# A change to a kernel

A Trainium2 kernel in raw Bass. Each change is traced through the code before it is run; then its result is given, and at the end why.

## The inputs

From the reference program:

~~~python
kernel_name = 'mk_adaln_attn_ffn_d2_seqx_r8_2a09cc'
~~~

The reference program's inputs, by name, type and shape:

~~~text
x: float32 [32, 32, 256]
itok_B_1_198: int32 [32]
itok_B_0_7: int32 [32]
cond_1: float32 [32, 1]
itok_Bx257_0_4111: int32 [32, 257]
itok_B_37_3939: int32 [32]
L0_cond_weights: float32 [200, 32, 32]
L0_attn_ln_g: float32 [256]
L0_attn_ln_b: float32 [256]
L0_attn_Wq: float32 [256, 256]
L0_attn_bq: float32 [256]
L0_attn_Wk: float32 [256, 256]
L0_attn_bk: float32 [256]
L0_attn_Wv: float32 [256, 256]
L0_attn_bv: float32 [256]
L0_attn_Wo: float32 [256, 256]
L0_attn_bo: float32 [256]
L0_cond2_Wg: float32 [256, 1024]
L0_cond2_Wu: float32 [256, 1024]
L0_cond2_Wd: float32 [1024, 256]
L0_cond2_Ag: float32 [8, 256, 16]
L0_cond2_Bg: float32 [8, 16, 1024]
L0_cond2_Au: float32 [8, 256, 16]
L0_cond2_Bu: float32 [8, 16, 1024]
L0_cond2_Ad: float32 [8, 1024, 16]
L0_cond2_Bd: float32 [8, 16, 256]
L0_ffn_w_gate: float32 [1024, 256]
L0_ffn_w_up: float32 [1024, 256]
L0_ffn_w_down: float32 [256, 1024]
L1_cond_Wq: float32 [256, 256]
L1_cond_Wk: float32 [256, 256]
L1_cond_Wv: float32 [256, 256]
L1_cond_Wo: float32 [256, 256]
L1_attn_Wq: float32 [256, 256]
L1_attn_Wk: float32 [256, 256]
L1_attn_Wv: float32 [256, 256]
L1_attn_Wo: float32 [256, 256]
L1_attn_bank_weights: float32 [16, 4]
L1_attn_memories: float32 [4, 16, 16, 16]
L1_attn_memory_norms: float32 [4, 16, 16]
L1_cond2_Wq: float32 [256, 256]
L1_cond2_Wk: float32 [128, 256]
L1_cond2_Wv: float32 [128, 256]
L1_cond2_Wo: float32 [256, 256]
L1_cond2_q_norm_scale: float32 [32]
L1_cond2_k_norm_scale: float32 [32]
L1_cond2_k_blocks: float32 [4112, 4, 16, 32]
L1_cond2_v_blocks: float32 [4112, 4, 16, 32]
L1_ffn_Wr: float32 [16, 256]
L1_ffn_bias: float32 [16]
L1_ffn_Wg: float32 [16, 256, 128]
L1_ffn_Wu: float32 [16, 256, 128]
L1_ffn_Wd: float32 [16, 128, 256]
L1_ffn_sWg: float32 [256, 128]
L1_ffn_sWu: float32 [256, 128]
L1_ffn_sWd: float32 [128, 256]
~~~

## The kernel

This version passes the check below. Parts that the changes do not touch are left out, as marked.

~~~python
import itertools
from contextlib import ExitStack
import numpy as np
import concourse.bass as bass
from concourse import mybir
F32 = mybir.dt.float32
F32R = mybir.dt.float32r
I32 = mybir.dt.int32
U32 = mybir.dt.uint32
ALU = mybir.AluOpType
ACT = mybir.ActivationFunctionType
AXX = mybir.AxisListType.X
P = 128
B, S, D = 32, 32, 256
# ... lines 15 to 22 left out
NE = 16
GRP, PHD = 4, 32
BLK, WIN, NSLOT = 16, 128, 257
NKEY = WIN + S
NU = (NKEY + BLK - 1) // BLK + 1
KVROWS = 16 * NSLOT * BLK
NGT = B + B * S // P
NWR = 3
# ... lines 31 to 36 left out
EARLY = ("ident", "ln_g", "ln_b", "adapter", "temp", "parity", "bq", "bk", "bo", "bk_parity")
NEG = -1.0e30
BIG = float(2 ** 17)
STEP = float(2 ** 100)
PI = float(np.pi)
def constants():
    p = np.arange(P)
    c = {}
    c["ident"] = np.eye(P, dtype=np.float32)
# ... lines 46 to 50 left out
    j = np.arange(NKEY)[None, :]
    t = (p % S)[:, None]
    c["band"] = np.where((j > t) & (j <= t + WIN), 0.0, NEG).astype(np.float32)
    c["jstep"] = np.broadcast_to(j.astype(np.float32) * np.float32(STEP), (P, NKEY))
# ... lines 55 to 67 left out
    c["jnum"] = np.broadcast_to(j.astype(np.float32), (P, NKEY))
# ... lines 69 to 77 left out
def chunks(w):
    k = w.shape[0] // P
# ... lines 80 to 82 left out
def layout(i):
# ... lines 84 to 108 left out
    for k in itertools.chain(EARLY, [k for k in small if k not in EARLY]):
        v = small[k]
        at[k] = (n, n + v.shape[1])
        n += v.shape[1]
# ... lines 113 to 129 left out
    ag, au, adn = [chunks(a.transpose(1, 0, 2).reshape(a.shape[1], -1)) for a in ad]
# ... lines 131 to 152 left out
    kv = [i["L1_cond2_" + n].transpose(0, 2, 1, 3).reshape(KVROWS, GRP * PHD) for n in ("k_blocks", "v_blocks")]
    f["cache"] = np.concatenate(kv, axis=1)
# ... lines 155 to 161 left out
def program(nc, small_at, x_tok_d, x_feat_d, mix_table, small_d, ints_d, wA_d, wB_d, wF_d, wG_d, wL_d, wP_d,
# ... lines 163 to 167 left out
    with ExitStack() as ctx:
        sems = {}
        def sem(name):
            if name not in sems:
                sems[name] = ctx.enter_context(nc.semaphore(name))
            return sems[name]
        def sb(name, cols, dt=F32):
            return ctx.enter_context(nc.sbuf_tensor(name, [P, cols], dt))
        small = sb("small", small_d.shape[1])
        ints = sb("ints", ints_d.shape[1], I32)
# ... lines 178 to 184 stand in the diff
        work = sb("work", 22016)
        work_at = nc.sbuf_base - 4 * work.shape[1]
        prep = sb("prep", 2048)
        prepi = sb("prepi", 640, I32)
        ps = ctx.enter_context(nc.psum_tensor("ps", [P, 8, 512], F32))
# ... lines 190 to 192 left out
        def cut(t, at, n):
            return t[:, at:at + n]
        ident = const("ident")
# ... lines 196 to 241 left out
        n_int = ints_d.shape[1] - NT - 1 - 2 * NT
        token_id = ints[:, n_int:n_int + 2 * NT]
        no_token = ints[:, n_int + 2 * NT:n_int + 2 * NT + 1]
        blank = cut(wmid, 5504, ROW)
# ... lines 246 to 262 left out
        class Attention:
            def __init__(self, inp, w_at, in_ready, load, biased, out_to):
                self.inp, self.in_ready, self.load, self.biased, self.out_to = inp, in_ready, load, biased, out_to
                w = cut(wmid, w_at, 2048).rearrange("p (m c o) -> p m c o", m=4, c=KC)
# ... lines 267 to 275 left out
            def tensor(self, pe):
# ... lines 277 to 283 left out
                def keys(q):
                    if q:
                        self.wait(pe, "k_kept", self.k_ops * q)
                    project(self.wk, q, K_BANK, "k_done")
# ... lines 288 to 300 left out
                def scores(q):
                    self.wait(pe, "k_kept", self.k_ops * (q + 1))
                    self.wait(pe, "q_kept", self.q_ops * (q + 1))
                    if q:
                        self.wait(pe, "scaled", 2 * q)
                    for g2 in range(2):
                        for c in range(KC):
                            for pr in range(4):
                                for j in range(4):
                                    t0 = (4 * (2 * q + g2) + j) * S
                                    mm = nc.tensor.matmul(
                                        ps[32 * j:32 * j + 32, pr, (2 * g2 + c) * 64:(2 * g2 + c + 1) * 64],
                                        qT[32 * pr:32 * pr + 32, c, t0:t0 + S], kpar[32 * pr:32 * pr + 32, c, :, t0:t0 + S],
                                        start=True, stop=True)
                    mm.then_inc(s("scores_done"), 1)
# ... lines 316 to 338 left out
                keys(0)
# ... lines 340 to 342 left out
                else:
                    keys(1)
                    self.first_wait(pe)
                    pe.wait_ge(sem(self.in_ready[0]), self.in_ready[1] + 4)
                scores(0)
                if self.second_input:
                    keys(1)
# ... lines 350 to 352 left out
                scores(1)
                keys(2)
                queries(2)
                value_rows(1)
                scores(2)
                weigh(0)
                keys(3)
# ... lines 360 to 364 left out
                scores(3)
# ... lines 366 to 456 left out
            def scalar(self, act):
# ... lines 458 to 480 left out
                def exponent(g):
# ... lines 482 to 484 left out
                    nc.scalar.activation(prob[g % 3], scor[:, g % 4, :], ACT.Exp).then_inc(s("exp_done"), 1)
                def place(g):
# ... lines 487 to 489 left out
                    for j in range(3):
                        q = slice(32 * j, 32 * j + 32)
                        nc.scalar.activation(pdiag[q, g % 2, :, q], scor[q, g % 4, :].rearrange("p (h k) -> p h k", h=NH),
                                             ACT.Copy).then_inc(s("placed"), 1)
                def keep_output(g):
                    self.wait(act, "pv_done", g + 1)
                    nc.scalar.activation(attT[:, :, g * P:(g + 1) * P],
                                         ps[:, O_BANK[g], 0:D].rearrange("p (c t) -> p c t", c=KC),
                                         ACT.Copy).then_inc(s("o_kept"), 1)
# ... lines 499 to 561 left out
        class Gated:
# ... lines 563 to 677 left out
            def x_split_scalar(self, act, n):
                h = slice(n * HALF, (n + 1) * HALF)
                for c in range(KC):
                    act.wait_ge(sem(self.in_ready[0]), self.in_ready[1] + 2 * n + c + 1)
                    nc.scalar.activation(self.xs[:, 0, c, h], self.source(n, c), ACT.Copy).then_inc(self.s("x_hi"), 1)
# ... lines 683 to 748 left out
            def split_down(self, act, k):
# ... lines 750 to 752 left out
                nc.scalar.activation(self.dns[:, k % 2, 0, 0:self.dn_cols], self.down[:, j, :], ACT.Copy).then_inc(s("dn_hi"), 1)
# ... lines 754 to 769 left out
            def scalar(self, act):
# ... lines 771 to 780 left out
                for i, (n, p) in enumerate(self.units):
# ... lines 782 to 791 left out
                    nc.scalar.activation(hs[:, i % 2, 0, :], hid[:, i % 3, :], ACT.Copy).then_inc(s("h_hi"), 1)
# ... lines 793 to 836 left out
        WT = 5
# ... lines 838 to 846 left out
        def prep_steps(dve):
            ts, tt, stt = nc.vector.tensor_scalar, nc.vector.tensor_tensor, nc.vector.scalar_tensor_tensor
# ... lines 849 to 889 left out
            for i in range(0, NGT, WT):
                shape = [P, WT, B * NWR]
                keys = key_row[:, i:i + WT].unsqueeze(2).to_broadcast(shape)
# ... lines 893 to 916 left out
            lim = float(np.nextafter(np.float32(np.pi), np.float32(0)))
# ... lines 918 to 928 left out
        def prep_schedule(first, later):
            counts, room, n = [], first, 0
            for k, (size, _) in enumerate(prep_steps(None)):
                if n and (room < size or k == N_SPREAD):
                    counts.append(n)
                    room, n = (first if len(counts) < UNITS else later), 0
                room, n = room - size, n + 1
            counts.append(n)
            assert sum(counts) == N_PREP and len(counts) < 2 * UNITS
# ... lines 938 to 940 left out
        assert SPREAD_UNIT < UNITS
        def prep_run(dve):
            steps = prep_steps(dve)
            done = [0]
            def run(n):
                for _ in range(n):
                    _, step = next(steps)
# ... lines 948 to 951 left out
                    step().then_inc(sem("prep_step"), 1)
                    done[0] += 1
            return run
        pairs = cut(wmid, 4096 + 1024, NH // 2 * 32).rearrange("p (i e) -> p i e", i=NH // 2)
        lin_wq = cut(wmid, 4096, 512).rearrange("p (c o) -> p c o", c=KC)
        lin_wo = cut(wmid, 4096 + 512, 512).rearrange("p (c o) -> p c o", c=KC)
        nrc = cut(wmid, 4096 + 1024 + NH // 2 * 32, KC * NBANK * NH).rearrange("p (c m) -> p c m", c=KC)
# ... lines 959 to 1069 left out
        def lin_coef(dve):
# ... lines 1071 to 1076 left out
            nc.vector.tensor_scalar(cactive, cactive, 1e-6, None, ALU.is_ge).then_inc(sem("lin_coef"), 1)
# ... lines 1078 to 1132 left out
        def lin_coef_scalar(act):
            nc.scalar.activation(rms[:, 8:12], rms[:, 8:12], ACT.Exp).then_inc(sem("lin_coef_exp"), 1)
            nc.scalar.activation(rms[:, 3:4], rms[:, 3:4], ACT.Exp).then_inc(sem("lin_coef_exp"), 1)
        def lin_first_scalar(act, c):
            act.wait_ge(sem("lin_neg"), c + 1)
            nc.scalar.activation(expo[:, c, :], neg[:, c, :], ACT.Exp).then_inc(sem("lin_exp"), 1)
        def lin_scalar(act):
            def keep_repeat(n, k):
                act.wait_ge(sem("lin_repeated"), 8 * n + k + 1)
                nc.scalar.activation(sig4[:, k, n * HALF:(n + 1) * HALF], ps[:, REP_BANK[k % 3], :], ACT.Copy)\
                    .then_inc(sem("lin_rep"), 1)
            def exponent(c):
# ... lines 1145 to 1147 left out
                nc.scalar.activation(expo[:, c, :], neg[:, c, :], ACT.Exp, scale=-1.0).then_inc(sem("lin_exp"), 1)
            def keep_memories(n):
                for c in range(KC):
                    act.wait_ge(sem("lin_mem"), 2 * n + c + 1)
                    nc.scalar.activation(comb[:, c, n * HALF:(n + 1) * HALF], ps[:, MEM_BANK[n][c], :],
                                         ACT.Copy).then_inc(sem("lin_comb"), 1)
# ... lines 1154 to 1168 left out
        kv = cut(wbig, 0, NGT * 256).rearrange("p (i f) -> p i f", i=NGT)
        raw_k = cut(wmid, 5120, 1024).rearrange("p (g k f) -> p g k f", g=NT, k=GRP)
        sqr_k = cut(wmid, 1024, 1024).rearrange("p (g k f) -> p g k f", g=NT, k=GRP)
        qtok = cut(wmid, 3072, 2048).rearrange("p (g f) -> p g f", g=NT)
        raw_q, sqr_q = (work[:, 0:8192].rearrange("p (n x) -> p n x", n=2)[:, :, i * 1024:(i + 1) * 1024]
                        .rearrange("p n (g k f) -> p n g k f", g=4, k=8) for i in range(2))
        turns_q = work[:, 0:8192].rearrange("p (n x) -> p n x", n=2)[:, :, 2048:4096] \
            .rearrange("p n (m g k f) -> p n m g k f", m=4, g=4, k=8)
        turns_k = cut(work, 6144, 1024).rearrange("p (m g k f) -> p m g k f", m=4, g=4, k=GRP)
        tables = cut(wmid, 0, 1024).rearrange("p (u m g f) -> p u m g f", u=2, m=4, g=NT)
        pT = cut(wmid, 0, 1024).rearrange("p (b a q) -> p b a q", b=4, a=2)
# ... lines 1180 to 1186 stand in the diff
        token_high = split_buf("token_rows_last", wbig_at, page_free + B // 4 * NKEY, P)
        token_r = [token_low[:, 0], token_low[:, 1], token_low[:, 2], token_high]
        assert page_free + B // 4 * NKEY + P <= wbig.shape[1]
        pst = small_buf(B * 6).rearrange("p (b x) -> p b x", b=B)
        oT = cut(wmid, 3072, 2048).rearrange("p (h t) -> p h t", h=2)
# ... lines 1192 to 1198 stand in the diff
        QT_BANK = ((0, 2), (6, 7))
        def half_of(name, n):
            u, heads, raw, sqr, turns = KIND[name]
            g = slice(4 * n, 4 * n + 4)
            ms = rms[:, 0:64] if name == "q" else rms[:, 64:96]
# ... lines 1204 to 1211 left out
        def make_tables(dve):
# ... lines 1213 to 1216 left out
            for u in (1, 0):
                for m, (w, at) in enumerate(((cosb, 0), (sinb, 16), (cosb, 16), (sinb, 0))):
                    nc.vector.tensor_tensor(tables[:, u, m], w, gsc[:, u:u + 1, at:at + 16].to_broadcast([P, NT, 16]),
# ... lines 1220 to 1224 left out
        def rotate(dve, name, n):
# ... lines 1226 to 1232 left out
            for m, f in enumerate((0, 16, 16, 0)):
                tt(turns[:, m], raw[:, :, :, f:f + 16], tab[:, m].unsqueeze(2).to_broadcast([P, 4, heads, 16]), ALU.mult)\
# ... lines 1235 to 1245 left out
            tt(o, o, ms.unsqueeze(3).to_broadcast([P, 4, heads, PHD]), ALU.mult).then_inc(sem("page_rot"), 1)
        def page_tensor(pe):
# ... lines 1248 to 1258 left out
            for c in range(KC):
                for k in range(KC):
                    tr = nc.tensor.transpose(ps[:, 4, c * D + k * P:c * D + (k + 1) * P], page_wo[:, k, c * P:(c + 1) * P], ident)
            tr.then_inc(sem("fold_turned"), 1)
# ... lines 1263 to 1275 left out
            for n in range(2):
                if n:
                    fold_shared()
                pe.wait_ge(sem("page_rot"), n + 3)
                pe.wait_ge(sem("page_v_raw"), 2)
                for hh in range(2):
                    for g in range(4 * n, 4 * n + 4):
                        tr = nc.tensor.transpose(ps[:, QT_BANK[n][hh], (g % 4) * P:(g % 4 + 1) * P],
                                                 qtok[:, g, hh * P:(hh + 1) * P], ident)
                    tr.then_inc(sem("page_qt"), 1)
            pe.wait_ge(sem("page_qm"), 8)
            pe.wait_ge(sem("page_table"), 10 + B // 4)
            pe.wait_ge(sem("page_token"), 2)
            def keys(q4):
# ... lines 1290 to 1306 stand in the diff
            def turn(b):
                pe.wait_ge(sem("page_norm"), 2 * (b + 1))
# ... lines 1309 to 1315 stand in the diff
                    pe.wait_ge(sem("page_lT"), q4)
                for a in range(2):
                    tr = nc.tensor.transpose(ps[:, 6, a * P:(a + 1) * P],
                                             plast[:, a, :, :].rearrange("p b j -> p (b j)"), ident)
                tr.then_inc(sem("page_lturned"), 1)
            def values(q4):
                pe.wait_ge(sem("page_lT"), q4 + 1)
# ... lines 1323 to 1326 left out
                for j in range(4):
                    for last in (True, False):
                        for g in range(GRP):
# ... lines 1330 to 1335 left out
                            else:
                                mm = nc.tensor.matmul(o, kv[:, 4 * q4 + j, P:2 * P][:, v], pT[:, j, g // 2, q],
                                                      start=False, stop=True)
                mm.then_inc(sem("page_pv"), 1)
            def logits(q4):
                pe.wait_ge(sem("page_o"), q4 + 1)
                for k in range(KC):
                    mm = nc.tensor.matmul(ps[:, LOGIT_BANK, D + q4 * NE:D + (q4 + 1) * NE], oT[:, k, q4 * P:(q4 + 1) * P],
                                          page_wo[:, k, D:D + NE], start=(k == 0), stop=(k == KC - 1))
                mm.then_inc(sem("route_logit"), 1)
# ... lines 1346 to 1354 stand in the diff
                    token_rows(pe, 0)
                if b == B - 2:
# ... lines 1357 to 1367 stand in the diff
                    values(b // 4 - 1)
                if b >= 4 and b % 4 == 3:
                    logits(b // 4 - 1)
            logits(B // 4 - 1)
            token_rows(pe, 2)
        def page_vector(dve):
            tt = nc.vector.tensor_tensor
            for name in ("k", "q"):
                for n in range(2):
                    rotate(dve, name, n)
            dve.wait_ge(sem("page_qt"), 3)
            for g in range(GRP):
                nc.vector.tensor_scalar(qmask[:, 16:32, g, 0, :], ps[:, QT_BANK[1][0], :].rearrange("p (b t) -> p b t", t=S),
# ... lines 1381 to 1387 stand in the diff
                nc.vector.reciprocal(pst[:, b, 4:6], pst[:, b, 2:4]).then_inc(sem("page_rec"), 1)
                dve.wait_ge(sem("page_rec"), b + 1)
# ... lines 1390 to 1396 stand in the diff
                dve.wait_ge(sem("page_turned"), b + 1)
                if b % 4 == 0 and b:
                    dve.wait_ge(sem("page_pv"), b // 4)
                nc.vector.tensor_copy(pT[:, b % 4], ps[:, 4 + b % 2, 0:2 * P].rearrange("p (a q) -> p a q", a=2))\
                    .then_inc(sem("page_pT"), 1)
            first = state["first_half"] = route_half(dve, 0)
            for b in range(B + 2):
                if b < B:
                    before(b)
                if 1 <= b <= B:
                    after(b - 1)
# ... lines 1408 to 1411 left out
        def page_scalar(act):
            def copies(name, n, bank, off):
# ... lines 1414 to 1416 left out
                nc.scalar.activation(raw.rearrange("p g k f -> p g (k f)"), got[:, :, 0:heads * PHD],
                                     ACT.Copy).then_inc(sem("page_raw"), 1)
# ... lines 1419 to 1421 left out
                if name == "k":
                    nc.scalar.activation(newkv[:, 4 * n:4 * n + 4, P:2 * P], got[:, :, P:2 * P],
                                         ACT.Copy).then_inc(sem("page_v_raw"), 1)
# ... lines 1425 to 1438 left out
            nc.scalar.activation(wo_turned.rearrange("p c k -> p (c k)"), ps[:, 4, :], ACT.Copy).then_inc(sem("fold_kept"), 1)
            act.wait_ge(sem("fold_done"), 2)
            nc.scalar.activation(page_wo[:, :, D:D + NE], ps[:, 5, 0:KC * NE].rearrange("p (k e) -> p k e", k=KC), ACT.Copy)\
                .then_inc(sem("fold_kept"), 1)
            def queries(n, hh, g):
                act.wait_ge(sem("page_qt"), 2 * n + hh + 1)
                nc.scalar.activation(qmask[:, 16 * n:16 * n + 16, g, hh, :],
                                     ps[:, QT_BANK[n][hh], :].rearrange("p (b t) -> p b t", t=S), ACT.Copy,
                                     scale=const("quad16")[:, g:g + 1]).then_inc(sem("page_qm"), 1)
            act.wait_ge(sem("page_rot"), 3)
# ... lines 1449 to 1453 left out
            def keep_last(q4):
# ... lines 1455 to 1457 left out
                nc.scalar.activation(plastT[:, q4 % 2], ps[:, 6, 0:2 * P].rearrange("p (a q) -> p a q", a=2),
                                     ACT.Copy).then_inc(sem("page_lT"), 1)
            def keep_output(q4):
                act.wait_ge(sem("page_pv"), q4 + 1)
                nc.scalar.activation(oT[:, :, q4 * P:(q4 + 1) * P].rearrange("p h (b t) -> p b h t", b=4),
                                     ps[:, 7, 0:256].rearrange("p (b h t) -> p b h t", b=4, h=2),
                                     ACT.Copy).then_inc(sem("page_o"), 1)
            def keep_keys(q4):
                kT = kTs[q4 % 2]
                act.wait_ge(sem("page_k"), q4 + 1)
                if q4 == 1:
                    act.wait_ge(sem("page_new"), 32)
                if q4 >= 2:
# ... lines 1471 to 1483 stand in the diff
            nc.scalar.activation(shared_gu, ps[:, 4, :], ACT.Copy).then_inc(sem("fold_kept"), 1)
            queries(1, 1, 0)
            queries(1, 1, 1)
            keep_keys(0)
            queries(1, 1, 2)
# ... lines 1489 to 1499 stand in the diff
                    keep_last(b // 4 - 1)
                if b == 20:
# ... lines 1502 to 1513 stand in the diff
                    keep_rows(act, 0)
            keep_last(B // 4 - 1)
            keep_output(B // 4 - 1)
        wr = wrt[:, :].rearrange("p (c e) -> p c e", c=KC)
# ... lines 1518 to 1525 left out
        def after(n, t=work, top=[r0 + 704]):
            top[0] += n
            return cut(t, top[0] - n, n)
        place = after(P).rearrange("p (g e) -> p g e", g=NT)
        own = after(P).rearrange("p (c g e) -> p c g e", c=2, g=4)
        before = after(P)
        placef = after(2 * NT).rearrange("p (c g) -> p c g", c=2)
        ebase, dbase, known, delta, second_at, second_delta = [after(NE) for _ in range(6)]
        tiles, ahead, upto = [[after(NE) for _ in range(2)] for _ in range(3)]
# ... lines 1535 to 1539 left out
        homes = [(wmid, 2048 + MOE_W * k) for k in range(5)] + [(wbig, 8000 + MOE_W * k) for k in range(2)]
# ... lines 1541 to 1547 left out
        y_tile = cut(work, 6656, 2048).rearrange("p (r f) -> p r f", r=8)
        o_at = 1024
        runs = [t.rearrange("p (r g e) -> p r g e", r=3, e=NE) for t in (cut(work, 0, 18 * NE), after(18 * NE))]
        ROUTE_BIASED, ROUTE_SHIFTED, ROUTE_UPTO = (8, 5), (14, 11), (23, 20)
        ROW_BANK = (0, 1, 4, 5)
# ... lines 1553 to 1561 stand in the diff
        jw = cut(work, o_at + 736, NOVER)
        chosen = cut(wbig, 0, 2 * T * D // P).rearrange("p (g c f) -> p g c f", g=NT, c=2)
        def token_rows(pe, g):
# ... lines 1565 to 1572 stand in the diff
            if g % 2 == 1:
                mm.then_inc(sem("rows_made"), 1)
        def count_ranks(pe, h):
            pe.wait_ge(sem(f"route_step{h}"), ROUTE_UPTO[h])
            if h == 0:
                pe.wait_ge(sem("page_kT"), 2 * (B // 4))
            first = runs[0][:, 2]
            nc.tensor.matmul(rank_of[h], before, runs[h][:, 0, 2:6], start=True, stop=False)
            nc.tensor.matmul(rank_of[h], const("ones"), runs[h][:, 2, 1:5], start=False, stop=True)
            if h == 1:
                nc.tensor.matmul(total_of[h], const("ones"), first[:, 5], start=True, stop=False)
            nc.tensor.matmul(total_of[h], const("ones"), runs[h][:, 2, 5], start=(h == 0), stop=True)\
# ... lines 1585 to 1591 left out
        def route_half(dve, h):
            tt, ts, stt = nc.vector.tensor_tensor, nc.vector.tensor_scalar, nc.vector.scalar_tensor_tensor
# ... lines 1594 to 1597 left out
            bc = lambda a: a.unsqueeze(2).to_broadcast([P, 4, NE])
            over_experts = lambda a: a.unsqueeze(1).to_broadcast([P, 4, NE])
            step = [4 * h]
            def done(ins):
                ins.then_inc(sem(f"route_step{h}"), 1)
                step[0] += 1
            def settled():
                dve.wait_ge(sem(f"route_step{h}"), step[0])
            if h == 0:
# ... lines 1607 to 1612 left out
                done(ts(ebase, e16, float(P), None, ALU.mult))
                yield
                done(ts(dbase, e16, -float(P), float(P * (NE - 1)), ALU.mult, ALU.add))
                yield
                done(tt(pairs_lt, e16.unsqueeze(1).to_broadcast([P, NE, NE]), e16.unsqueeze(2).to_broadcast([P, NE, NE]), ALU.is_lt))
                yield
                settled()
                done(ts(pairs_lt, pairs_lt, float(P), None, ALU.mult))
                yield
                yield
            if h == 0:
                dve.wait_ge(sem("route_exp"), 1)
            else:
                dve.wait_ge(sem("route_logit"), NT)
            source = logit[:, g] if h == 0 else ps[:, LOGIT_BANK, D + 64:D + P].rearrange("p (g e) -> p g e", g=4)
            done(tt(logit[:, g], source, over_experts(const("rbias")), ALU.add))
            assert step[0] == ROUTE_BIASED[h]
            yield
            settled()
# ... lines 1632 to 1635 left out
            settled()
            done(tt(prb[:, g], logit[:, g], bc(best[:, g, 0]), ALU.subtract))
            yield
            done(tt(rst[:, g, 0:2], best[:, g, 0:2], best[:, g, 0:1].to_broadcast([P, 4, 2]), ALU.subtract))
            assert step[0] == ROUTE_SHIFTED[h]
# ... lines 1641 to 1645 left out
            settled()
            done(nc.vector.tensor_copy(bidx[:, g], bidxu[:, g]))
            yield
            settled()
            done(tt(pick[:, :, g], e16.unsqueeze(1).unsqueeze(1).to_broadcast([P, 2, 4, NE]),
                    bidx[:, g, 0:2].rearrange("p g c -> p c g").unsqueeze(3).to_broadcast([P, 2, 4, NE]), ALU.is_equal))
# ... lines 1652 to 1654 left out
            settled()
            done(tt(runs[h][:, 0, 2:6], pick[:, 0, g], pick[:, 1, g], ALU.add))
            yield
            settled()
            done(tt(runs[h][:, 1, 2:6], runs[h][:, 0, 2:6], runs[h][:, 0, 1:5], ALU.add))
            yield
            settled()
            done(tt(runs[h][:, 2, 2:6], runs[h][:, 1, 2:6], runs[h][:, 1, 0:4], ALU.add))
            assert step[0] == ROUTE_UPTO[h]
            yield
            if h == 0:
                settled()
                done(nc.vector.tensor_copy(runs[1][:, :, 1], runs[0][:, 2, 5].unsqueeze(1).to_broadcast([P, 3, NE])))
            dve.wait_ge(sem("route_exp"), 2 * h + 3)
            done(reduce(rst[:, g, 2], prb[:, g], AXX, ALU.add))
            yield
            settled()
            done(stt(rst[:, g, 3], rst[:, g, 2], 1e-9, rst[:, g, 0], ALU.mult, ALU.add))
            yield
            settled()
            done(tt(rst[:, g, 3], rst[:, g, 3], rst[:, g, 1], ALU.add))
            yield
            settled()
            done(nc.vector.reciprocal(rst[:, g, 4], rst[:, g, 3]))
            yield
            if h == 0:
                yield
            if h == 1:
                settled()
                done(tt(rows_both[:, :, g, D], rst[:, g, 0:2].rearrange("p g c -> p c g"),
# ... lines 1685 to 1707 stand in the diff
                done(tt(place[:, g], place[:, g], over, ALU.add))
            yield
            settled()
            if h == 0:
                done(tt(delta, ahead[0], dbase, ALU.add))
                yield
                done(stt(upto[0], tiles[0], float(P), ahead[0], ALU.mult, ALU.add))
                yield
# ... lines 1716 to 1723 stand in the diff
                done(tt(place[:, g], place[:, g], over, ALU.add))
                yield
            else:
                done(tt(second_delta, ahead[1], known, ALU.subtract))
                settled()
                done(tt(later, later, over_experts(second_delta), ALU.mult))
                settled()
                done(tt(place[:, g], place[:, g], later, ALU.add))
            settled()
            done(tt(own, place[:, g].unsqueeze(1).to_broadcast([P, 2, 4, NE]), pick[:, :, g], ALU.mult))
            yield
            settled()
            done(reduce(placef[:, :, g], own, AXX, ALU.add))
            yield
            settled()
            nc.vector.tensor_copy(placei[:, :, g], placef[:, :, g]).then_inc(sem("route_place"), 1)
            state["route_step"] = step[0]
# ... lines 1741 to 1751 left out
        def over_vector(dve):
            tt, ts = nc.vector.tensor_tensor, nc.vector.tensor_scalar
            step = [state["route_step"]]
            def link(ins):
                ins.then_inc(sem("route_step1"), 1)
                step[0] += 1
                dve.wait_ge(sem("route_step1"), step[0])
            by_tile = lambda a: a.unsqueeze(1).to_broadcast([P, NOVER, NE])
            number = ebase[:, 0:NOVER].unsqueeze(2).to_broadcast([P, NOVER, NE])
            link(tt(tiles[1], tiles[1], tiles[0], ALU.subtract))
            link(nc.vector.scalar_tensor_tensor(ahead[1], ahead[1], upto[0][:, NE - 1:NE], ahead[0], ALU.add, ALU.subtract))
            link(nc.vector.scalar_tensor_tensor(upto[1], tiles[1], float(P), ahead[1], ALU.mult, ALU.add))
# ... lines 1764 to 1773 left out
            link(ts(jw, jw, float(P), const("slot_at"), ALU.mult, ALU.add))
# ... lines 1775 to 1780 left out
        def experts_tensor(pe):
            def turn(t):
# ... lines 1783 to 1785 left out
                for k in range(KC):
                    tr = nc.tensor.transpose(ps[:, 6 + t % 2, k * P:(k + 1) * P], tile_x(t)[:, k * P:(k + 1) * P], ident)
                tr.then_inc(sem("tile_turned"), 1)
# ... lines 1789 to 1815 left out
            for q in range(4):
                pe.wait_ge(sem("chosen_sum"), q + 1)
                for k in range(KC):
                    for g in (2 * q, 2 * q + 1):
                        tr = nc.tensor.transpose(ps[:, 2 * q + k, (g % 2) * P:(g % 2 + 1) * P], chosen[:, g, 0, k * P:(k + 1) * P],
                                                 ident)
                tr.then_inc(sem("chosen_turned"), 1)
# ... lines 1823 to 1849 left out
        def experts_scalar(act):
            for t in range(N_TILE + 1):
# ... lines 1852 to 1856 left out
                if t >= 1:
# ... lines 1858 to 1863 left out
                    nc.scalar.activation(y_tile[:, u % 8, :], ps[:, 4 + u % 2, 0:D], ACT.Copy, scale=tile_x(u)[:, D:D + 1])\
# ... lines 1865 to 1884 left out
        def route_exponents(act, h):
            g = slice(4 * h, 4 * h + 4)
            act.wait_ge(sem(f"route_step{h}"), ROUTE_SHIFTED[h])
            nc.scalar.activation(prb[:, g], prb[:, g], ACT.Exp).then_inc(sem("route_exp"), 1)
            nc.scalar.activation(rst[:, g, 0:2], rst[:, g, 0:2], ACT.Exp).then_inc(sem("route_exp"), 1)
        def keep_rows(act, b):
            act.wait_ge(sem("rows_made"), b + 1)
            for c in range(2):
                nc.scalar.activation(rows_of[c][:, 2 * b:2 * b + 2, 0:D],
                                     ps[:, ROW_BANK[b], :].rearrange("p (g f) -> p g f", g=2), ACT.Copy)\
# ... lines 1895 to 1913 left out
        wguB, wdB = weights(wF_d.shape[1], (2 * KC, HID), (HID // P, D))
# ... lines 1915 to 1924 left out
        def prep_tensor(pe, i):
# ... lines 1926 to 1928 left out
            nc.tensor.transpose(ps[:, 3, 0:B], krow[:, 0:P], ident[0:B, 0:B])
# ... lines 1930 to 1943 left out
        def cached_rows(pool, i):
# ... lines 1945 to 1947 left out
            for t in range(i * B // UNITS, (i + 1) * B // UNITS):
                gather(kv[:, t, :], cache, key_rowi[:, t:t + 1]).then_inc(sem("cached"), 16)
# ... lines 1950 to 1955 left out
        SHARED_BANK, SUM_BANK = ((7, LOGIT_BANK), (3, 2)), ((0, 1), (4, 5))
        def shared_tensor(pe):
            gu = shared_gu.rearrange("p (k m j) -> p k m j", k=KC, m=2)
            def gate_up(n):
                for m in range(2):
                    if SHARED_BANK[n][m] == LOGIT_BANK:
# ... lines 1962 to 1979 left out
        def shared_vector(dve):
            over = over_vector(dve)
            next(over)
            next(over)
# ... lines 1984 to 2003 left out
        def _(sp):
# ... lines 2005 to 2007 left out
            for pair in range(NT // 2):
                sp.wait_ge(sem(f"mix_gather{pair}"), 32)
                if pair == 1:
                    sp.dma_start(wmid[:, 0:2048], wA_d).then_inc(sem("ld_wA"), 16)
# ... lines 2012 to 2020 left out
            sp.dma_start(wbig[:, n:n + wG_d.shape[1]], wG_d).then_inc(sem("ld_wG"), 16)
            sp.dma_start(wmid[:, 2048:4096], wB_d).then_inc(sem("ld_late"), 16)
            sp.dma_start(wmid[:, 4096:4096 + wL_d.shape[1]], wL_d).then_inc(sem("ld_late"), 16)
            sp.dma_start(wrt[:, :], wR_d).then_inc(sem("ld_late"), 16)
            sp.wait_ge(sem("att_out"), ATT_TOTAL["out"])
            sp.dma_start(sorted_d.rearrange("(t p) f -> p t f", p=P),
                         blank.unsqueeze(1).to_broadcast([P, N_TILE, ROW])).then_inc(sem("sorted_blank"), 16)
# ... lines 2028 to 2030 left out
            for n in range(2):
                sp.wait_ge(sem("page_rot"), n + 1)
# ... lines 2033 to 2064 left out
        def _(pool):
# ... lines 2066 to 2085 left out
            pool.wait_ge(sem("page_rot"), 2)
            for n, t in enumerate(order):
# ... lines 2088 to 2090 left out
                gather(kv[:, t, :], new_kv, new_rowi[:, t:t + 1], T - 1).then_inc(sem(f"overlay{q4 % 4}"), 16)
# ... lines 2092 to 2095 left out
        def _(act):
            act.wait_ge(sem("masks"), 1)
            z = zeros.unsqueeze(1).to_broadcast([P, 8, 512])
            nc.scalar.activation(vpar.rearrange("p g a h d -> p g (a h d)"), z, ACT.Copy).then_inc(sem("zeroed"), 1)
# ... lines 2100 to 2172 left out
        def _(pe):
# ... lines 2174 to 2181 left out
            def mix_turn(h):
                for c in range(KC):
                    for g in range(4 * h, 4 * h + 4):
                        pe.wait_ge(sem("mix_norm"), g + 1)
                        tr = nc.tensor.transpose(ps[:, 4 + 2 * c + h, (g % 4) * P:(g % 4 + 1) * P],
                                                 xn_tok[:, g, c * P:(c + 1) * P], ident)
                    tr.then_inc(sem("mix_turned"), 1)
# ... lines 2189 to 2218 left out
~~~

## The check

Each version is built for the chip and then run in the instruction-level simulator with its race detector on. The run must end, and the outputs must be finite and agree with the reference within bounds. A version can fail by a data race, a semaphore race, a deadlock, NaN or inf, wrong values, a read of memory that it has not written, or a refusal by the build. The simulator fills memory that was never written with NaN and refuses most reads of bytes that still belong to an earlier tile.

## Change 1, to the kernel above

~~~diff
--- before.py
+++ after.py
@@ -178,7 +178,7 @@
         xT = sb("xT", KC * T)[:, :].rearrange("p (c t) -> p c t", c=KC)
         wbig = sb("wbig", wF_d.shape[1] + wG_d.shape[1])
         wbig_at = nc.sbuf_base - 4 * wbig.shape[1]
-        wmid = sb("wmid", max(wA_d.shape[1] + wB_d.shape[1] + wL_d.shape[1], 6272))
+        wmid = sb("wmid", max(wA_d.shape[1] + wB_d.shape[1] + wL_d.shape[1], 6400))
         wmid_at = nc.sbuf_base - 4 * wmid.shape[1]
         wpage = wbig[:, MOE_COLS:MOE_COLS + wP_d.shape[1]]
         wrt = sb("wrt", wR_d.shape[1])
@@ -1180,7 +1180,7 @@
         plast = cut(wmid, 1024, 256).rearrange("p (a b j) -> p a b j", a=2, b=4)
         plastT = cut(wmid, 1280, 512).rearrange("p (r a q) -> p r a q", r=2, a=2)
         vlast = cut(wmid, 1792, 1024).rearrange("p (r b f) -> p r b f", r=2, b=4)
-        pex = cut(wmid, 5120, 960).rearrange("p (r a j) -> p r a j", r=3, a=2)
+        pex = cut(wmid, 5120, 1280).rearrange("p (r a j) -> p r a j", r=4, a=2)
         page_free = MOE_COLS + wP_d.shape[1]
         masks = split_buf("masks", wbig_at, page_free, B // 4 * NKEY).rearrange("p (q j) -> p q j", q=B // 4)
         token_low = split_buf("token_rows", work_at, 10880, 3 * P).rearrange("p (j q) -> p j q", j=3)
@@ -1192,7 +1192,8 @@
         page_w = cut(wpage, 0, 1024).rearrange("p (c o) -> p c o", c=KC)
         page_wo = cut(wpage, 1024, KC * (D + NE)).rearrange("p (c o) -> p c o", c=KC)
         wo_turned = cut(wmid, 2048, 512).rearrange("p (c k) -> p c k", c=KC)
-        LOGIT_BANK = 6
+        LOGIT_BANK, NEW_AT = 6, D + P
+        SCORE_BANK = (1, 2, 3)
         gsc = small_buf(KC * PHD).rearrange("p (a f) -> p a f", a=2)
         KIND = dict(q=(0, 8, raw_q, sqr_q, turns_q), k=(1, GRP, raw_k, sqr_k, turns_k))
         KV_AT, Q_AT = 0, 4
@@ -1290,17 +1291,24 @@
                 pe.wait_ge(sem(f"overlay{q4 % 4}"), 16 * 5 * (q4 // 4 + 1))
                 if q4:
                     pe.wait_ge(sem("page_kT"), 2 * q4)
+                if q4 == 1:
+                    pe.wait_ge(sem("page_qm"), 12)
+                    pe.wait_ge(sem("page_rot"), 8)
+                if q4 >= 2:
+                    pe.wait_ge(sem("page_lT"), q4 - 1)
+                if q4 == 6:
+                    pe.wait_ge(sem("route_exp"), 1)
                 for j in range(4):
                     nc.tensor.transpose(ps[:, 0, j * P:(j + 1) * P], kv[:, 4 * q4 + j, 0:P], ident)
-                nc.tensor.transpose(ps[:, 1, 0:P], kv[:, B + q4, 0:P], ident).then_inc(sem("page_k"), 1)
+                nc.tensor.transpose(ps[:, LOGIT_BANK if q4 else 5, NEW_AT:NEW_AT + P], kv[:, B + q4, 0:P], ident).then_inc(sem("page_k"), 1)
             def scores(b):
                 pe.wait_ge(sem("page_kT"), 2 * (b // 4) + 2)
-                if b >= 2:
-                    pe.wait_ge(sem("page_exp"), 2 * b - 2)
-                nc.tensor.matmul(ps[:, 2 + b % 2, 0:2 * NKEY].rearrange("p (a j) -> p a j", a=2), token_r[b % 4],
+                if b >= 3:
+                    pe.wait_ge(sem("page_exp"), 2 * b - 4)
+                nc.tensor.matmul(ps[:, SCORE_BANK[b % 3], 0:2 * NKEY].rearrange("p (a j) -> p a j", a=2), token_r[b % 4],
                                  masks[:, b // 4, :].unsqueeze(1).to_broadcast([P, 2, NKEY]), start=True, stop=False)
                 for a in range(2):
-                    mm = nc.tensor.matmul(ps[:, 2 + b % 2, a * NKEY:(a + 1) * NKEY],
+                    mm = nc.tensor.matmul(ps[:, SCORE_BANK[b % 3], a * NKEY:(a + 1) * NKEY],
                                           qmask[:, b, 2 * a:2 * a + 2, :, :].rearrange("p g h t -> p (g h t)"),
                                           kTs[b // 4 % 2][:, b % 4, :], start=False, stop=(a == 1))
                 mm.then_inc(sem("page_scores"), 1)
@@ -1309,7 +1317,7 @@
                 if b >= 2:
                     pe.wait_ge(sem("page_pT"), b - 1)
                 for a in range(2):
-                    tr = nc.tensor.transpose(ps[:, 4 + b % 2, a * P:(a + 1) * P], pex[:, b % 3, a, 0:P], ident)
+                    tr = nc.tensor.transpose(ps[:, 4 + b % 2, a * P:(a + 1) * P], pex[:, b % 4, a, 0:P], ident)
                 tr.then_inc(sem("page_turned"), 1)
             def turn_last(q4):
                 if q4:
@@ -1346,9 +1354,12 @@
             pe.wait_ge(sem("fold_kept"), 4)
             keys(0)
             scores(0)
+            scores(1)
             for b in range(B + 2):
-                if b + 1 < B:
-                    scores(b + 1)
+                if b % 4 == 1 and b // 4 + 1 < B // 4:
+                    keys(b // 4 + 1)
+                if b + 2 < B:
+                    scores(b + 2)
                 if b == B - 5:
                     count_ranks(pe, 0)
                 if b == B - 3:
@@ -1357,11 +1368,6 @@
                     token_rows(pe, 1)
                 if 1 <= b <= B:
                     turn(b - 1)
-                if b % 4 == 1 and b // 4 + 1 < B // 4:
-                    keys(b // 4 + 1)
-                if b == 4:
-                    pe.wait_ge(sem("page_qm"), 12)
-                    pe.wait_ge(sem("page_rot"), 8)
                 if b >= 4 and b % 4 == 0:
                     turn_last(b // 4 - 1)
                 if b >= 4 and b % 4 == 1:
@@ -1381,7 +1387,7 @@
                                         const("quad16")[:, g:g + 1], None, ALU.mult).then_inc(sem("page_rot"), 1)
             def before(b):
                 dve.wait_ge(sem("page_scores"), b + 1)
-                nc.vector.tensor_reduce(pst[:, b, 0:2], ps[:, 2 + b % 2, 0:2 * NKEY].rearrange("p (a j) -> p a j", a=2),
+                nc.vector.tensor_reduce(pst[:, b, 0:2], ps[:, SCORE_BANK[b % 3], 0:2 * NKEY].rearrange("p (a j) -> p a j", a=2),
                                         AXX, ALU.max, negate=True).then_inc(sem("page_max"), 1)
             def after(b):
                 dve.wait_ge(sem("page_exp"), 2 * b + 2)
@@ -1390,7 +1396,7 @@
                 r = pst[:, b, 4:6].unsqueeze(2)
                 if b % 4 == 0 and b:
                     dve.wait_ge(sem("page_lturned"), b // 4)
-                x = pex[:, b % 3]
+                x = pex[:, b % 4]
                 tt(plast[:, :, b % 4, :], x[:, :, P:NKEY], r.to_broadcast([P, 2, S]), ALU.mult).then_inc(sem("page_norm"), 1)
                 tt(x[:, :, 0:P], x[:, :, 0:P], r.to_broadcast([P, 2, P]), ALU.mult).then_inc(sem("page_norm"), 1)
             def keep(b):
@@ -1471,13 +1477,13 @@
                     act.wait_ge(sem("page_scores"), 4 * q4 - 4)
                 nc.scalar.activation(kT[:, :, 0:P], ps[:, 0, :].rearrange("p (b j) -> p b j", b=4), ACT.Copy)\
                     .then_inc(sem("page_kT"), 1)
-                nc.scalar.activation(kT[:, :, P:NKEY], ps[:, 1, 0:P].rearrange("p (b j) -> p b j", b=4), ACT.Copy)\
+                nc.scalar.activation(kT[:, :, P:NKEY], ps[:, LOGIT_BANK if q4 else 5, NEW_AT:NEW_AT + P].rearrange("p (b j) -> p b j", b=4), ACT.Copy)\
                     .then_inc(sem("page_kT"), 1)
-            def last_values(q4):
+            def last_values(q4, part):
                 act.wait_ge(sem(f"overlay{q4 % 4}"), 16 * 5 * (q4 // 4 + 1))
                 if q4 >= 2:
                     act.wait_ge(sem("page_pv"), q4 - 1)
-                for j in range(4):
+                for j in part:
                     nc.scalar.activation(vlast[:, q4 % 2, j], kv[:, B + q4, P:2 * P], ACT.Copy, scale=const("quad")[:, j:j + 1])\
                         .then_inc(sem("page_vlast"), 1)
             act.wait_ge(sem("fold_done"), 3)
@@ -1489,11 +1495,11 @@
             queries(1, 1, 3)
             for b in range(B):
                 act.wait_ge(sem("page_max"), b + 1)
-                if b >= 3:
-                    act.wait_ge(sem("page_turned"), b - 2)
-                    act.wait_ge(sem("page_norm"), 2 * b - 4)
+                if b >= 4:
+                    act.wait_ge(sem("page_turned"), b - 3)
+                    act.wait_ge(sem("page_norm"), 2 * b - 6)
                 for a in range(2):
-                    nc.scalar.activation(pex[:, b % 3, a, :], ps[:, 2 + b % 2, a * NKEY:(a + 1) * NKEY], ACT.Exp,
+                    nc.scalar.activation(pex[:, b % 4, a, :], ps[:, SCORE_BANK[b % 3], a * NKEY:(a + 1) * NKEY], ACT.Exp,
                                          bias=pst[:, b, a:a + 1], accum_out=pst[:, b, 2 + a:3 + a])\
                         .then_inc(sem("page_exp"), 1)
                 if b % 4 == 0 and b:
@@ -1502,12 +1508,12 @@
                     act.wait_ge(sem("route_logit"), 4)
                     nc.scalar.activation(logit[:, 0:4], ps[:, LOGIT_BANK, D:D + 64].rearrange("p (g e) -> p g e", g=4), ACT.Copy)\
                         .then_inc(sem("route_exp"), 1)
-                if b % 4 == 2 and b // 4 + 1 < B // 4:
+                if b % 4 == 1 and b // 4 + 1 < B // 4:
                     keep_keys(b // 4 + 1)
                 if b % 4 == 2 and b > 2:
                     keep_output(b // 4 - 1)
-                if b % 4 == 3:
-                    last_values(b // 4)
+                if b % 4 != 1:
+                    last_values(b // 4, {0: (0,), 2: (1,), 3: (2, 3)}[b % 4])
                 if b == 25:
                     route_exponents(act, 0)
                 if b == B - 1:
@@ -1553,9 +1559,10 @@
         pairs_lt = after(NE * NE).rearrange("p (a b) -> p a b", a=NE)
         behind = cut(work, 288, NE * NE).rearrange("p (a b) -> p a b", a=NE)
         steps7 = cut(work, 288, NE * 7).rearrange("p (e k) -> p e k", e=NE)
-        rank_of = [ps[:, 1 + h, P:P + 64].rearrange("p (g e) -> p g e", g=4) for h in range(2)]
-        total_of = [ps[:, 1 + h, P + 64:P + 64 + NE] for h in range(2)]
-        RANKS_READ = 37
+        ranked = [ps[:, 2 * h, P:P + 64 + NE] for h in range(2)]
+        rank_kept = after(64 + NE)
+        rank_of, total_of = [[x[:, 0:64].rearrange("p (g e) -> p g e", g=4) for x in ranked], [x[:, 64:64 + NE] for x in ranked]]
+        RANKS_READ = 29
         over_t = cut(work, o_at, NOVER * NE).rearrange("p (j e) -> p j e", j=NOVER)
         over_oh = cut(work, o_at + 256, NOVER * NE).rearrange("p (j e) -> p j e", j=NOVER)
         over_b = cut(work, o_at + 496, NOVER * NE).rearrange("p (j e) -> p j e", j=NOVER)
@@ -1565,8 +1572,9 @@
             b = ROW_BANK[g // 2]
             if g == 0:
                 pe.wait_ge(sem("page_kT"), 2 * (B // 4))
+                pe.wait_ge(sem("route_step0"), RANKS_READ)
             if g == 2:
-                pe.wait_ge(sem("route_step0"), RANKS_READ)
+                pe.wait_ge(sem("page_exp"), 2 * B)
             for k in range(KC):
                 mm = nc.tensor.matmul(ps[:, b, (g % 2) * D:(g % 2 + 1) * D], oT[:, k, g * P:(g + 1) * P], page_wo[:, k, 0:D],
                                       start=(k == 0), stop=(k == KC - 1))
@@ -1685,23 +1693,31 @@
                         rst[:, g, 4].unsqueeze(1).to_broadcast([P, 2, 4]), ALU.mult))
             dve.wait_ge(sem("route_rank"), h + 1)
             over, later = own[:, 0], own[:, 1]
-            done(stt(steps7, total_of[h].unsqueeze(2).to_broadcast([P, NE, 7]), 1.0 / P,
+            rank, total = rank_of[h], total_of[h]
+            if h == 0:
+                done(nc.vector.tensor_copy(rank_kept, ranked[0]))
+                assert step[0] == RANKS_READ
+                rank = rank_kept[:, 0:64].rearrange("p (g e) -> p g e", g=4)
+                total = rank_kept[:, 64:64 + NE]
+                yield
+                settled()
+            done(stt(steps7, total.unsqueeze(2).to_broadcast([P, NE, 7]), 1.0 / P,
                      e16[:, 1:8].unsqueeze(1).to_broadcast([P, NE, 7]), ALU.mult, ALU.is_gt))
             yield
             if h == 1:
-                done(tt(place[:, g], rank_of[h], over_experts(ebase), ALU.add))
+                done(tt(place[:, g], rank, over_experts(ebase), ALU.add))
             settled()
             done(reduce(tiles[h], steps7, AXX, ALU.add))
             if h == 0:
-                done(tt(place[:, g], rank_of[h], over_experts(ebase), ALU.add))
+                done(tt(place[:, g], rank, over_experts(ebase), ALU.add))
                 yield
             else:
-                done(stt(over, rank_of[h], float(P), over_experts(delta), ALU.is_ge, ALU.mult))
+                done(stt(over, rank, float(P), over_experts(delta), ALU.is_ge, ALU.mult))
             settled()
             done(tt(behind, pairs_lt, tiles[h].unsqueeze(1).to_broadcast([P, NE, NE]), ALU.mult))
             yield
             if h == 1:
-                done(tt(later, rank_of[1], over_experts(second_at), ALU.is_ge))
+                done(tt(later, rank, over_experts(second_at), ALU.is_ge))
             settled()
             done(reduce(ahead[h], behind, AXX, ALU.add))
             if h == 1:
@@ -1716,8 +1732,7 @@
                 done(ts(second_at, tiles[0], float(P), float(P), ALU.mult, ALU.add))
                 yield
                 settled()
-                done(stt(over, rank_of[h], float(P), over_experts(delta), ALU.is_ge, ALU.mult))
-                assert step[0] == RANKS_READ
+                done(stt(over, rank, float(P), over_experts(delta), ALU.is_ge, ALU.mult))
                 yield
                 done(stt(known, upto[0], upto[0][:, NE - 1:NE], ahead[0], ALU.subtract, ALU.add))
                 settled()
~~~

### Trace

1. Hunks in order.
 - `wmid` minimum width goes from 6272 to 6400.
 - `pex` goes from three slots to four (1280 columns at wmid 5120).
 - `NEW_AT` = 384 and `SCORE_BANK` = (1,2,3) are new.
 - `keys` writes the new-key transpose to bank 5 (q4=0) or bank 6 at 384:512, with new waits on `page_qm`, `page_rot`, `page_lT` and `route_exp`.
 - `scores` rotates over three banks and runs two blocks ahead. `turn` uses `b % 4`. The PE loop moves `keys` before `scores` and drops the b==4 waits.
 - DVE `before`/`after` follow the new bank and slot.
 - ACT `keep_keys` reads the new place and moves to b%4==1. `last_values` is split over b%4 of 0, 2 and 3. The exp waits move by one.
 - Rank outputs go to banks 0 and 2. `rank_kept` is a new 80-column buffer. `RANKS_READ` goes from 37 to 29, `token_rows` waits change, and `route_half` copies the h=0 ranks first.

2. Pex size and reuse. NKEY is 160, so a slot is 2*160 = 320 and four are 1280, ending at 6400. Exp(4) writes slot 0 and waits `page_turned` 1 (turn(0)) and `page_norm` 2 (both multiplies of after(0)). Exp(31) waits 28 and 56, which are turn(27) and after(27). DVE and PE index with the same `b % 4`, so reuse is covered. The growth is 512 bytes per partition; the SBUF total cannot be formed from the printed lines. Who else uses 6080:6400? `raw_k` reaches 6144, but its rotation precedes `page_max` in DVE order. `homes` in wmid has an unseen width and unseen load waits.

3. Score banks. Scores(0), (1), (2) use banks 1, 2, 3 with no exp wait; scores(3) returns to bank 1 and waits `page_exp` 2, both halves of exp(0). Exp(0) itself waited `page_max` 1, so the DVE read is over too. Scores(16) waits 28, which is exp(13), and 13%3 = 16%3. Scores(31) waits 58, exp(28), same bank. Bank 2 also held QT_BANK[0][1]; `page_qm` 8 precedes. The accumulation in each bank is one start=True over 320 columns and two adding matmuls, with no other group open there.

4. New keys at q4=0 in bank 5. `pe.wait_ge(sem("fold_kept"), 4)` stands in front, and ACT's read of bank 5 for `page_wo` is one of the four. Turn(1) later writes bank 5, but scores(0) waited `page_kT` 2, so `keep_keys(0)` has finished reading.

5. Bank 6 is now shared by three writers: turn_last 0:256, logits 256:384, new keys 384:512. The Trainium skill's PSUM page makes two engines in one bank and quadrant an error whatever the columns, so each write needs all readers finished.
 - keys(1), PE b=1: waits `page_rot` 8, the end of DVE's qmask reads of bank 6. ACT's last queries read bank 7, covered by `page_qm` 12. ACT issues them before its loop, so no cycle.
 - turn_last(k-1), PE b=4k: scores(4k) at PE b=4k-2 waited `page_kT` 2k+2, so `keep_keys(k)` is done.
 - keys(k+1), PE b=4k+1: waits `page_lT` k, so `keep_last(k-1)` is done. For k=1 that is 1, produced at ACT b=4 after turn_last(0) at PE b=4.
 - logits(k-1), PE b=4k+3: scores(4k+4) at PE b=4k+2 waited `page_kT` 2k+4, so `keep_keys(k+1)` is done; values(k-1) waited `page_lT`.
 - ACT's logit read at b=20 follows keep_last(4), hence turn_last(4). The next PE write is keys(6) at b=21, held by `route_exp` 1. Its inputs (logits(3) at PE b=19, turn_last(4) at b=20) are earlier on PE, so no deadlock.
 The start=True clears hit only completed groups.

6. Removed b==4 waits. Scores(16) and later read the second half of qmask, and values writes bank 7. Both come after keys(1), which carries the same two waits.

7. ACT `keep_keys(q4)` at b=4q4-3 waits `page_k` q4+1, issued at PE b=4q4-3 before scores(4q4-1). ACT has by then needed scores(4q4-3), issued at PE b=4q4-5, and from q4=2 on also turn_last(q4-2), issued at PE b=4q4-4. The kT slot wait `page_scores` 4q4-4 is below the 4q4-2 already issued blocks being multiplied. No cycle. Bank 0 is reused by keys after `page_kT` 2q4.

8. `last_values` early parts: j=0 at b=4q4, j=1 at 4q4+2, j=2,3 at 4q4+3; all four once, total unchanged. Slot reuse waits `page_pv` q4-1, values(q4-2), at PE b=4q4-3, earlier than needed. At q4=0, j=0 writes wmid 1792:1920, formerly `sqr_k`. ACT has waited `page_max` 1, which DVE reaches only after its rotations. `wo_turned` from 2048 is guarded by `fold_done` 3.

9. Ranks, h=0, bank 0. `count_ranks(pe, 0)` at PE b=27 waits `page_kT` 16, so ACT has left bank 0. DVE then copies 80 fp32 columns PSUM to SBUF, legal for VectorE. Steps: 23, then 24 runs copy, 25 reduce, 26, 27, 28 reciprocal, 29 rank copy, so `RANKS_READ = 29` matches the assert. `settled()` precedes the first read of `rank_kept`. token_rows(0) writes bank 0 only after step 29.
 For h=1, bank 2 was last read by exp(31) (31%3=1). DVE's route_half(1) needs `route_logit` 8, so `page_o` 8, after all ACT exps; count_ranks waits step 20 beyond that. token_rows(2) in bank 1 waits `page_exp` 64, covering exp(30).

10. Can the new wait in token_rows(0), at PE b=29, deadlock? PE has issued scores(31) but not turn(28). If DVE's `keep(28)` runs in iteration 30, step 29 must come by iteration 29. The lines that pull the generator are left out.
 The passing code gives bounds. The `route_exp` 1 wait cannot be met before DVE iteration 20, and step 23 must exist by about iteration 27 for count_ranks at PE b=27. At least nine resumes lie between, so the rate exceeds one per iteration. At two, step 23 falls near 25 and step 29, six resumes later, near 28. The wait for `route_rank` there is fed by PE b=27, reachable by then. It fits narrowly; an unseen rate could break it.

11. `rank_kept = after(80)` shifts only later `after` allocations in `work`. Its position depends on the unseen `r0`, so an overlap cannot be checked. ACT keep_rows(0) at b=31 needs token_rows(1) at PE b=30, which needs only step 10's wait and earlier work.

12. Weighing: no printed line leaves an access unordered. The riskiest new access is the bank 6 transpose against ACT and DVE readers, closed by the `page_lT`, `route_exp` and `page_rot` waits in `keys` and the `page_kT` wait in `scores`. The remaining doubts, ranked, are a deadlock at the step-29 wait, then an unseen overlap in `work` or `wmid`. The forecast is a pass.

Verdict before the run: it passes the check (chance of passing: 78 in 100).

### Result

The version passed the check. It also gave the right result on a Trainium2 chip.

## Why change 1 passed

A near version failed with a data race:

~~~text
PsumBankConflict: PSUM bank conflict (core 0): DVE READ(ps) and the earlier PE WRITE(ps) both use PSUM bank 6, partitions 0-31, and nothing orders them: the earlier instruction is PE instruction #1812 and engine DVE is only synchronized with PE instructions through #1803.
Prior Instruction I-5962 :  PE Matmult out=[dt.float32@ps_set+3456:[[4096, 128], [1, 128]]] in=[dt.float32@small_set:[[2868, 128], [1, 128]], dt.float32@wbig_set+8192:[[16128, 128], [1, 128]]] start_tensor_calc=True stop_tensor_calc=True is_transpose=True tile_size=(128, 128) tile_position=(0, 0)  update:S[page_k]++1
[cut]
~~~

From that version to this one:

~~~diff
--- before.py
+++ after.py
@@ -1301,5 +1301,5 @@
                 for j in range(4):
                     nc.tensor.transpose(ps[:, 0, j * P:(j + 1) * P], kv[:, 4 * q4 + j, 0:P], ident)
-                nc.tensor.transpose(ps[:, LOGIT_BANK, NEW_AT:NEW_AT + P], kv[:, B + q4, 0:P], ident).then_inc(sem("page_k"), 1)
+                nc.tensor.transpose(ps[:, LOGIT_BANK if q4 else 5, NEW_AT:NEW_AT + P], kv[:, B + q4, 0:P], ident).then_inc(sem("page_k"), 1)
             def scores(b):
                 pe.wait_ge(sem("page_kT"), 2 * (b // 4) + 2)
@@ -1478,5 +1478,5 @@
                 nc.scalar.activation(kT[:, :, 0:P], ps[:, 0, :].rearrange("p (b j) -> p b j", b=4), ACT.Copy)\
                     .then_inc(sem("page_kT"), 1)
-                nc.scalar.activation(kT[:, :, P:NKEY], ps[:, LOGIT_BANK, NEW_AT:NEW_AT + P].rearrange("p (b j) -> p b j", b=4), ACT.Copy)\
+                nc.scalar.activation(kT[:, :, P:NKEY], ps[:, LOGIT_BANK if q4 else 5, NEW_AT:NEW_AT + P].rearrange("p (b j) -> p b j", b=4), ACT.Copy)\
                     .then_inc(sem("page_kT"), 1)
             def last_values(q4, part):
~~~

The easiest place to break is PSUM bank 6, which now also holds the new-key transposes. DVE reads it for `qmask` through `QT_BANK[1][0]`, after `dve.wait_ge(sem("page_qt"), 3)`. Before `keys(0)`, PE waits `page_qm` 8, which counts only ACT copies. The `page_rot` 8 wait that covers DVE's four reads stands under `if q4 == 1`.

The near version sent `keys(0)` to bank 6 as well. Its message names that pair: a transpose at `ps_set+3456` (6 × 512 + 384) with `S[page_k]++1`, against the DVE read, DVE being synchronised only through #1803.

`LOGIT_BANK if q4 else 5`, in both writer and reader, moves the first trip to bank 5. There PE has waited `fold_kept` 4, and turn(1) comes after `page_kT` 2. From `keys(1)` on, `page_rot` 8, `page_lT`, `route_exp` and `page_kT` separate bank 6's users. The kernel before the change wrote these transposes to bank 1 and held bank 6's next writer, `turn_last(0)`, behind `page_rot` 8.

The deciding rule, from the PSUM page and the message: two engines in one bank and quadrant need an order, even at disjoint columns. The near version on a chip: not run.

The trace in hindsight. The forecast was right. Steps 4 and 5 decided it, by separating the first trip in bank 5 from the later ones in bank 6.

Some points rest on left-out lines: step 2's 512 bytes (less if the weight widths already exceed 6272), step 4's claim that the `page_wo` copy is "one of the four", and step 10's "at least nine resumes" and the iteration of `keep(28)`. The six resumes from step 23 to step 29 recount correctly.

The pass settles step 10's deadlock doubt and shows the build found space. It found no unordered overlap for `rank_kept` or the wider `pex` in this run, and the chip result was right.

To carry over. When a transpose moves into a PSUM bank that other engines read, check its first trip separately: each reader of that bank in the same quadrant, on every engine, must be ordered before that write, as by a wait that covers it, and a wait guarded by a later trip does not serve it.
